# A change to a kernel

A Trainium2 kernel in Tile. Each change is traced through the code before it is run; then its result is given, and at the end why.

## The inputs

From the reference program:

~~~python
kernel_name = 'mk_decoder_postln_d2_seqx_r4_3867a3'
~~~

The reference program's inputs, by name, type and shape:

~~~text
x: float32 [4, 512, 512]
ctx_512: float32 [4, 512, 128]
L0_attn_Wq: float32 [512, 512]
L0_attn_bq: float32 [512]
L0_attn_Wk: float32 [512, 512]
L0_attn_bk: float32 [512]
L0_attn_Wv: float32 [512, 512]
L0_attn_bv: float32 [512]
L0_attn_Wo: float32 [512, 512]
L0_attn_bo: float32 [512]
L0_ffn_w_gate: float32 [2048, 512]
L0_ffn_w_up: float32 [2048, 512]
L0_ffn_w_down: float32 [512, 2048]
L1_attn_Wq: float32 [512, 512]
L1_attn_bq: float32 [512]
L1_attn_Wk: float32 [512, 512]
L1_attn_bk: float32 [512]
L1_attn_Wv: float32 [512, 512]
L1_attn_bv: float32 [512]
L1_attn_Wo: float32 [512, 512]
L1_attn_bo: float32 [512]
L1_xattn_Wq: float32 [128, 128]
L1_xattn_Wk: float32 [128, 128]
L1_xattn_gamma_raw: float32 []
L1_ffn_router_w: float32 [16, 512]
L1_ffn_router_bias: float32 [16]
L1_ffn_Wu: float32 [16, 512, 256]
L1_ffn_Wg: float32 [16, 512, 256]
L1_ffn_Wd: float32 [16, 256, 512]
L1_ffn_Su: float32 [1, 512, 512]
L1_ffn_Sg: float32 [1, 512, 512]
L1_ffn_Sd: float32 [1, 512, 512]
~~~

## The kernel

This version passes the check below. Parts that the changes do not touch are left out, as marked.

~~~python
import math
from contextlib import ExitStack, contextmanager, nullcontext
from itertools import chain, count
import numpy as np
import concourse.bass as bass
import concourse.tile as tile
from concourse import mybir
from concourse.bass import ts
from concourse.masks import make_causal_mask, make_identity
from concourse._compat import with_exitstack
F32 = mybir.dt.float32
BF16 = mybir.dt.bfloat16
U32 = mybir.dt.uint32
AF = mybir.ActivationFunctionType
ALU = mybir.AluOpType
AX = mybir.AxisListType
PSUM = bass.MemoryType.PSUM
P = 128
B, S, D = 4, 512, 512
NT = S // P
NK = D // P
NE = 16
NF = 2048
TOPK = max(1, int(S * 0.3))
NEG = -1e30
LOWEST = -3.4028235e38
LN_EPS = 1e-5
Q_EPS = 1e-5
MAGIC = 12582912.0
@with_exitstack
def decoder_kernel(ctx: ExitStack, tc: tile.TileContext, a: dict, out: bass.AP):
    nc = tc.nc
    V, A, G, T = nc.vector, nc.scalar, nc.gpsimd, nc.tensor
    const = ctx.enter_context(tc.tile_pool(name="const", bufs=1))
    small = ctx.enter_context(tc.tile_pool(name="small", bufs=4))
    ps = {}
    @contextmanager
    def psum(pairs, tps, mms):
        with tc.tile_pool(name="ps_sc", bufs=pairs, space=PSUM) as sc, tc.tile_pool(
            name="ps_tp", bufs=tps, space=PSUM
        ) as tp, tc.tile_pool(name="ps_mm", bufs=mms, space=PSUM) as mm:
            ps.update(sc=sc, tp=tp, mm=mm)
            yield
    def psum_pair():
        return ps["sc"].tile([P, 2, 512], F32, tag="sc", name="sc")
    def psum_tp(dt=F32, n=4):
        return ps["tp"].tile([P, n, P], dt, tag="tp", name="tp")
    def psum_mm():
        return ps["mm"].tile([P, 512], F32, tag="mm", name="mm")
    ident = const.tile([P, P], F32, tag="ident", name="ident")
    make_identity(nc, ident)
    ident16 = const.tile([P, P], BF16, tag="ident16", name="ident16")
    make_identity(nc, ident16)
    mask16 = const.tile([P, P], BF16, tag="mask16", name="mask16")
    make_causal_mask(nc, mask16, NEG)
    eps_t = const.tile([P, 1], F32, tag="eps", name="eps_t")
    G.memset(eps_t, LN_EPS)
    ones = const.tile([P, P], F32, tag="ones", name="ones")
    G.memset(ones, 1.0)
    had = const.tile([P, P], F32, tag="had", name="had")
    nc.sync.dma_start(had, a["hadamard"])
    iota_i = const.tile([P, NE], mybir.dt.int32, tag="iotai", name="iota_i")
    G.iota(iota_i, pattern=[[1, NE]], base=0, channel_multiplier=0)
    iota = const.tile([P, NE], F32, tag="iota", name="iota")
    V.tensor_copy(iota, iota_i)
    thr = const.tile([P, B * NT], F32, tag="thr", name="thr")
    ctx_parts = [tc.dram_tile([P, B * S], BF16, name=f"ctx_part{k}") for k in range(3)]
    X = []
    for b in range(B):
        xb = const.tile([P, NT, D], F32, tag=f"x{b}", name=f"x{b}")
        X.append(xb)
    def load_x(b):
        nc.sync.dma_start(
            X[b], a["x"][ts(b, S), :].rearrange("(t p) d -> p t d", p=P)
        )
    def layernorm(b, x=None):
        x = X[b] if x is None else x
        st = small.tile([P, NT, 6], F32, tag="bst", name="bst")
        mv = small.tile([P, NT, 2], F32, tag="bmv", name="bmv")
        for i in range(NT):
            V.bn_stats(st[:, i, :], x[:, i, :])
            V.bn_aggr(mv[:, i, :], st[:, i, :])
        sd = small.tile([P, NT], F32, tag="bsd", name="bsd")
        A.activation(sd, mv[:, :, 1], AF.Sqrt, bias=eps_t)
        rs = small.tile([P, NT], F32, tag="brs", name="brs")
        V.reciprocal(rs, sd)
        for i in range(NT):
            V.tensor_scalar(
                x[:, i, :], x[:, i, :], mv[:, i, 0:1], rs[:, i : i + 1],
                ALU.subtract, ALU.mult,
            )
    def transposed(b, dst, scale=None):
        for i in range(NT):
            tp = psum_tp()
            for c in range(NK):
                T.transpose(tp[:, c, :], X[b][:, i, ts(c, P)], ident)
            if i % 2:
                A.activation(dst[:, :, ts(i, P)], tp, AF.Copy, scale=scale or 1.0)
            elif scale is None:
                V.tensor_copy(dst[:, :, ts(i, P)], tp)
            else:
                V.tensor_scalar(dst[:, :, ts(i, P)], tp, scale, None, ALU.mult)
    def self_attention(pre, first, background=lambda: None):
        HD, NG, NJ = 32, 4, 4
        scale = 1.0 / math.sqrt(HD)
        with tc.tile_pool(name=pre + "w", bufs=1) as wp, tc.tile_pool(
            name=pre + "qkv", bufs=2
        ) as qp, tc.tile_pool(name=pre + "o", bufs=2) as po:
            w = {}
            bias = {}
            for k in "qkvo":
                if k in "qk":
                    bias[k] = wp.tile([P, NK], F32, tag="b" + k, name=pre + "b" + k)
                    nc.scalar.dma_start(bias[k], a[f"{pre}_attn_b{k}"])
                else:
                    bias[k] = wp.tile([P, D], F32, tag="b" + k, name=pre + "b" + k)
# ... lines 117 to 119 left out
                w[k] = wp.tile([P, NK, D], F32, tag="w" + k, name=pre + "w" + k)
# ... lines 121 to 123 left out
            ones16 = wp.tile([P, P], BF16, tag="ones16", name="ones16")
            G.memset(ones16, 1.0)
            PM = []
            VA = []
            for k in range(2):
                t = wp.tile([P, NT, NJ, 32], BF16, tag=f"pm{k}", name=f"pm{k}")
                G.memset(t, 0.0)
                PM.append(t)
                t = wp.tile([P, NT, 4 * NG, 2 * HD], F32, tag=f"va{k}", name=f"va{k}")
                G.memset(t, 1.0)
                VA.append(t)
            def project(b):
                xt = wp.tile([P, NK, S], F32, tag="xt", name="xt")
                if first:
                    nc.sync.dma_start(
                        xt, a["xT"][:, ts(b, S)].rearrange("(c p) t -> p c t", p=P)
                    )
                    load_x(b)
                else:
                    transposed(b, xt)
                G.tensor_tensor(
                    X[b], X[b], bias["o"].unsqueeze(1).to_broadcast([P, NT, D]), ALU.add
                )
                qT = qp.tile([P, NK, S], F32, tag="qT", name="qT")
                kT = qp.tile([P, NK, S], F32, tag="kT", name="kT")
                va = VA[b % 2]
                for f in range(NK):
                    pp = psum_pair()
                    for j, k in enumerate("qk"):
                        for c in range(NK):
                            T.matmul(
                                pp[:, j, :], w[k][:, c, ts(f, P)], xt[:, c, :],
                                start=(c == 0), stop=(c == NK - 1),
                            )
                    V.tensor_scalar(
                        qT[:, f, :], pp[:, 0, :], bias["q"][:, f : f + 1], scale,
                        ALU.add, ALU.mult,
                    )
                    A.activation(
                        kT[:, f, :], pp[:, 1, :], AF.Identity, bias=bias["k"][:, f : f + 1]
                    )
                    pv = psum_mm()
                    for c in range(NK):
                        T.matmul(
                            pv, xt[:, c, ts(f, P)], w["v"][:, c, :],
                            start=(c == 0), stop=(c == NK - 1),
                        )
                    V.tensor_tensor(
                        va[:, f, :, :HD], pv.rearrange("p (h e) -> p h e", e=HD),
                        bias["v"].rearrange("p (h e) -> p h e", e=HD), ALU.add,
                    )
                    yield qT, kT, va
            def maxima(g, i, qkv, nm):
                qT, kT, _ = qkv
                n = (i + 1) * P
                sc = [psum_pair() for _ in range(NJ // 2)]
                for r in range(NJ):
                    rows = slice(HD * r, HD * (r + 1))
                    T.matmul(
                        sc[r // 2][:, r % 2, :n], qT[rows, g, ts(i, P)], kT[rows, g, :n],
                        start=True, stop=False,
                    )
                for r in range(NJ):
                    T.matmul(
                        sc[r // 2][:, r % 2, n - P : n], ident16, mask16,
                        start=False, stop=True,
                    )
                for h in range(NJ // 2):
                    V.tensor_reduce(
                        nm[:, i, 2 * h : 2 * h + 2], sc[h][:, :, :n], AX.X, ALU.max, negate=True
                    )
            def parts(g, nm):
                pm = PM[g % 2]
                rest = po.tile([P, NT, NJ], F32, tag="rest", name="rest")
                V.tensor_copy(pm[:, :, :, 0], nm)
                V.tensor_tensor(rest, nm, pm[:, :, :, 0], ALU.subtract)
                V.tensor_copy(pm[:, :, :, 1], rest)
                V.tensor_tensor(rest, rest, pm[:, :, :, 1], ALU.subtract)
                V.tensor_copy(pm[:, :, :, 2], rest)
                tp = psum_tp(BF16)
                for i in range(NT):
                    T.transpose(tp[:, i, :], pm[:, i].rearrange("p j e -> p (j e)"), ident16)
                nmT = po.tile([P, S], BF16, tag="nmT", name="nmT")
                A.copy(nmT, tp.rearrange("p i t -> p (i t)"))
                return nmT
            def softmax(g, kb, qkv, nmT):
                qT, kT, _ = qkv
                q = slice(kb * P, S)
                n = S - kb * P
                p = po.tile([P, NJ, n], F32, tag=f"p{kb}", name=f"p{kb}", bufs=1)
                sc = [psum_pair() for _ in range(NJ // 2)]
                for r in range(NJ):
                    rows = slice(HD * r, HD * (r + 1))
                    T.matmul(
                        sc[r // 2][:, r % 2, :n], kT[rows, g, ts(kb, P)], qT[rows, g, q],
                        start=True, stop=False,
                    )
                for r in range(NJ):
                    rows = slice(32 * r, 32 * r + 3)
                    T.matmul(
                        sc[r // 2][:, r % 2, :n], ones16[rows], nmT[rows, q],
                        start=False, stop=False,
                    )
                for r in range(NJ):
                    T.matmul(sc[r // 2][:, r % 2, :P], mask16, ident16, start=False, stop=True)
                for h in range(NJ // 2):
                    A.activation(p[:, 2 * h : 2 * h + 2, :], sc[h][:, :, :n], AF.Exp)
                return p
            def values(g, o, pr, va, kbs):
                for kb in kbs:
                    for j in range(NJ):
                        cols = slice(64 * (j % 2), 64 * (j % 2 + 1))
                        T.matmul(
                            o[cols, j // 2, kb * P :], va[:, kb, NJ * g + j, :], pr[kb][:, j, :],
                            start=(kb == 0), stop=(kb == NT - 1),
                        )
                    background()
            def finish(g, oT, oc):
                for h in range(2):
                    tp = psum_tp()
                    for i in range(NT):
                        T.transpose(tp[:, i, :], oT[:, h, ts(i, P)], ident)
                    tv = tp.rearrange("p i (j e) -> p i j e", e=2 * HD)
                    ri = small.tile([P, NT, 2], F32, tag="ri", name="ri")
                    V.reciprocal(ri, tv[:, :, :, HD])
                    f = (NJ * g + 2 * h) * HD
                    V.tensor_tensor(
                        oc[:, :, f : f + 2 * HD].rearrange("p i (j e) -> p i j e", e=HD),
                        tv[:, :, :, :HD], ri.unsqueeze(3).to_broadcast([P, NT, 2, HD]), ALU.mult,
                    )
            def output(b, oc):
                for i in range(NT):
                    tp = psum_tp()
                    for c in range(NK):
                        T.transpose(tp[:, c, :], oc[:, i, ts(c, P)], ident)
                    ocT = po.tile([P, NK, P], F32, tag="ocT", name="ocT")
                    A.copy(ocT, tp)
                    pw = psum_mm()
                    for c in range(NK):
                        T.matmul(
                            pw, ocT[:, c, :], w["o"][:, c, :],
                            start=(c == 0), stop=(c == NK - 1),
                        )
                    V.tensor_tensor(X[b][:, i, :], pw, X[b][:, i, :], ALU.add)
                layernorm(b)
            total = B * NG
            for qkv in project(0):
                pass
            new, old, nmT, oT, oc = qkv, None, None, None, None
            for n in range(total + 1):
                b, g = divmod(n, NG)
                if g == 0 and n < total:
                    new = qkv
                    coming = project(b + 1) if b + 1 < B else iter(())
                pr = []
                nm = po.tile([P, NT, NJ], F32, tag="nm", name="nm")
                for i in range(NT):
                    if n < total:
                        maxima(g, i, new, nm)
                    if n:
                        pr.append(softmax((n - 1) % NG, i, old, nmT))
                    if i == 1 and oT is not None:
                        if n % NG == 2:
                            oc = po.tile([P, NT, D], F32, tag="oc", name="oc", bufs=1)
                        finish((n - 2) % NG, oT, oc)
                        if n % NG == 1:
                            output(n // NG - 1, oc)
                if n:
                    o = psum_pair()
                    values((n - 1) % NG, o, pr, old[2], range(NT // 2))
                if n < total:
                    nmT = parts(g, nm)
                if n:
                    values((n - 1) % NG, o, pr, old[2], range(NT // 2, NT))
                    oT = po.tile([P, 2, S], F32, tag="oT", name="oT")
                    V.tensor_copy(oT[:, 0, :], o[:, 0, :])
                    A.copy(oT[:, 1, :], o[:, 1, :])
                old = new
                qkv = next(coming, qkv)
            finish(NG - 1, oT, oc)
            output(B - 1, oc)
    def split_context(pool):
        for b in range(B):
            ct = pool.tile([P, S], F32, tag="ct", name="ct")
            nc.sync.dma_start(ct, a["ctxT"][:, ts(b, S)])
            G.tensor_scalar(ct, ct, 0.25, None, ALU.mult)
            for k in range(3):
                c = pool.tile([P, S], BF16, tag=f"ct{k}", name=f"ct{k}")
                G.tensor_copy(c, ct)
                nc.sync.dma_start(ctx_parts[k][:, ts(b, S)], c)
                if k < 2:
                    G.tensor_tensor(ct, ct, c, ALU.subtract)
            yield
    def cross_attention(background):
        HD, NG, NJ, NP = 16, 8, 4, 8
        KPART = (0, 1, 2, 0, 1, 2, 0, 1)
        with tc.tile_pool(name="ck", bufs=1) as kp, tc.tile_pool(
            name="cx", bufs=2
        ) as xp, tc.tile_pool(name="cpt", bufs=3) as pt, tc.tile_pool(
            name="co", bufs=2
        ) as po:
            KS, KL, VA, XL = [], [], [], []
            for k in range(2):
                KS.append(kp.tile([P, NG, S], BF16, tag=f"ks{k}", name=f"ks{k}"))
                t = kp.tile([P, NG, S], BF16, tag=f"kl{k}", name=f"kl{k}")
                G.memset(t, 1.0)
                KL.append(t)
                t = kp.tile([P, NT, NG, 32], F32, tag=f"va{k}", name=f"va{k}")
                G.memset(t, 1.0)
                VA.append(t)
            for k in range(3):
                t = kp.tile([P, NT, NJ, 32], BF16, tag=f"xl{k}", name=f"xl{k}")
                G.memset(t, 0.0)
                XL.append(t)
            def load(b):
                def part(k):
                    return ctx_parts[k][:, ts(b, S)].rearrange("(g d) t -> d g t", d=HD)
# ... lines 341 to 344 left out
                cv = xp.tile([P, NT, P], F32, tag="cv", name="cv")
# ... lines 346 to 351 left out
            def mine(n):
                b, g = divmod(n, NG)
                return X[b][:, :, g * NJ * HD : (g + 1) * NJ * HD].rearrange(
                    "p i (j e) -> p i j e", e=HD
                )
            def queries(n):
# ... lines 358 to 360 left out
                xs = xp.tile([P, NT, NJ, NP, HD], BF16, tag="xs", name="xs")
                rest = xp.tile([P, NT, NJ, HD], F32, tag="rest", name="rest")
# ... lines 363 to 370 left out
                qs = xp.tile([P, NJ, NT, P], BF16, tag="qs", name="qs", bufs=3)
# ... lines 372 to 383 left out
            def maxima(n, i, h, qs, nm):
                b, g = divmod(n, NG)
                sc = psum_pair()
                for j in range(2):
                    T.matmul(
                        sc[:, j, :], qs[:, 2 * h + j, i, :], KS[b % 2][:, g, :],
                        start=True, stop=True,
                    )
                V.tensor_reduce(
                    nm[:, i, 2 * h : 2 * h + 2], sc, AX.X, ALU.max, negate=True
                )
            def least(n, nm):
# ... lines 396 to 404 left out
                ql = xp.tile([P, NT * P], BF16, tag="ql", name="ql")
                V.tensor_copy(ql, tp.rearrange("p i t -> p (i t)"))
                return ql
            def softmax(n, kb, qs, ql):
                b, g = divmod(n, NG)
                p = pt.tile([P, NJ, S], F32, tag="p", name="p")
                sc = [psum_pair() for _ in range(NJ // 2)]
                for j in range(NJ):
                    T.matmul(
                        sc[j // 2][:, j % 2, :], KS[b % 2][:, g, ts(kb, P)],
                        qs[:, j].rearrange("p i t -> p (i t)"), start=True, stop=False,
                    )
                for j in range(NJ):
                    rows = slice(32 * j, 32 * (j + 1))
                    T.matmul(
                        sc[j // 2][:, j % 2, :], KL[b % 2][rows, g, ts(kb, P)], ql[rows],
                        start=False, stop=True,
                    )
                for h in range(NJ // 2):
                    A.activation(p[:, 2 * h : 2 * h + 2, :], sc[h], AF.Exp)
                return p
            def values(n, kb, o, p):
                b, g = divmod(n, NG)
                for j in range(NJ):
                    T.matmul(
                        o[32 * j : 32 * (j + 1), :], VA[b % 2][:, kb, g, :], p[:, j, :],
                        start=(kb == 0), stop=(kb == NT - 1),
                    )
                if kb == NT - 1:
                    oT = po.tile([P, S], F32, tag="oT", name="oT")
                    V.tensor_copy(oT, o)
                    return oT
            def finish(n, oT):
                b, g = divmod(n, NG)
                tp = psum_tp()
                for i in range(NT):
                    T.transpose(tp[:, i, :], oT[:, ts(i, P)], ident)
                tv = tp.rearrange("p i (j e) -> p i j e", e=32)
                ri = small.tile([P, NT, NJ], F32, tag="ri", name="ri")
                V.reciprocal(ri, tv[:, :, :, HD])
                oc = po.tile([P, NT, NJ, HD], F32, tag="oc", name="oc")
                V.tensor_tensor(
                    oc, tv[:, :, :, :HD],
                    ri.unsqueeze(3).to_broadcast([P, NT, NJ, HD]), ALU.mult,
                )
                G.tensor_tensor(mine(n), oc, mine(n), ALU.add)
                if g == NG - 1:
                    layernorm(b)
            total = B * NG
            q0, q1, ql, late = queries(0), None, None, None
            for n in range(total + 1):
                nm = po.tile([P, NT, NJ], F32, tag="nm", name="nm")
# ... lines 457 to 481 left out
    def ternary(pool, stage, name, rows, cols):
        src = a[name].rearrange("(c p) o -> p c o", p=P)
        nc_, step = rows // P, 1024
        q = pool.tile([P, nc_, cols], BF16, tag=name, name=name + "_q")
# ... lines 486 to 490 left out
        def load(p):
            shape = src[:, p[0], p[1]].shape
            w = stage.tile(list(shape), F32, tag="w", name="w")
            nc.scalar.dma_start(w, src[:, p[0], p[1]])
            return w
        def steps():
            part = small.tile([P, len(pieces)], F32, tag="wpart", name="wpart")
# ... lines 498 to 502 left out
            tot = small.tile([P, 1], F32, tag="wtot", name="wtot")
# ... lines 504 to 507 left out
            inv = small.tile([P, 1], F32, tag="winv", name="winv")
# ... lines 509 to 515 left out
        mean = pool.tile([P, 1], F32, tag=name + "m", name=name + "_m")
        return q, mean, steps()
    def quantized(x, t, q, c=1.0):
        m = small.tile([P, 1], F32, tag="qm", name="qm")
        V.tensor_reduce(m, x, AX.X, ALU.max, apply_absolute_value=True)
        V.tensor_scalar(m, m, c, Q_EPS, ALU.mult, ALU.max)
        r = small.tile([P, 1], F32, tag="qr", name="qr")
        V.reciprocal(r, m)
        V.tensor_scalar(r, r, 128.0, c, ALU.mult, ALU.mult)
        V.tensor_scalar(t, x, r, MAGIC, ALU.mult, ALU.add)
        V.tensor_scalar(q, t, MAGIC, 127.0, ALU.subtract, ALU.min)
        return m
    def ffn0(gate, up, down):
        NC = NF // P
        with tc.tile_pool(name="fx", bufs=2) as xp, tc.tile_pool(
            name="fh", bufs=2
        ) as hp, tc.tile_pool(name="fy", bufs=5) as yp:
            (wg, mg, _), (wu, mu, _), (wd, md, _) = gate, up, down
            def front(b, i):
                x = X[b][:, i, :]
                t = xp.tile([P, D], F32, tag="t", name="t")
                xq = xp.tile([P, D], BF16, tag="xq", name="xq")
# ... lines 538 to 541 left out
                xqT = xp.tile([P, NK, P], BF16, tag="xqT", name="xqT")
                V.tensor_copy(xqT, tp)
                sg = small.tile([P, 1], F32, tag="sg", name="sg")
                V.tensor_scalar(sg, m, mg, 1.0 / 128.0, ALU.mult, ALU.mult)
                su = small.tile([P, 1], F32, tag="su", name="su")
                V.tensor_scalar(su, m, mu, 1.0 / 128.0, ALU.mult, ALU.mult)
                y = yp.tile([P, NF], F32, tag="y", name="y")
                for f in range(NF // 512):
# ... lines 550 to 556 left out
                    g = hp.tile([P, 512], F32, tag="g", name="g")
                    A.activation(g, pp[:, 0, :], AF.Silu, scale=sg)
                    h = hp.tile([P, 512], F32, tag="h", name="h")
# ... lines 560 to 563 left out
                    hT = hp.tile([P, 4, P], F32, tag="hT", name="hT")
# ... lines 565 to 570 left out
            def back(b, i, y):
                x = X[b][:, i, :]
                k = P
                while k < NF:
                    z = yp.tile([P, NF], F32, tag="y", name="y")
# ... lines 576 to 580 left out
                t2 = yp.tile([P, NF], F32, tag="y", name="y")
                yq = hp.tile([P, NF], BF16, tag="yq", name="yq")
                m2 = quantized(y, t2, yq, float(np.float32(1.0 / np.sqrt(NF))))
                sd = small.tile([P, 1], F32, tag="sd", name="sd")
                V.tensor_scalar(sd, m2, md, 1.0 / 128.0, ALU.mult, ALU.mult)
                yqT = hp.tile([P, NC, P], BF16, tag="yqT", name="yqT")
# ... lines 587 to 607 left out
    class Similarities:
        def __init__(self, pool):
            self.pool, self.b = pool, None
            self.w = []
            for k in "qk":
                w = pool.tile([P, P], F32, tag="sw" + k, name="sw" + k)
                nc.sync.dma_start(w, a[f"L1_xattn_W{k}"])
                self.w.append(w)
        def tile(self, b, i):
            if self.b != b:
                self.b = b
                cT = self.pool.tile([P, S], F32, tag="scT", name="scT")
                nc.sync.dma_start(cT, a["ctxT"][:, ts(b, S)])
                self.qk = []
                for k in range(2):
                    ps = psum_tp().rearrange("p n t -> p (n t)")
                    T.matmul(ps, self.w[k], cT, start=True, stop=True)
                    t = self.pool.tile([P, S], F32, tag=f"sqk{k}", name=f"sqk{k}")
                    V.tensor_copy(t, ps)
                    self.qk.append(t)
            ps = psum_tp().rearrange("p n t -> p (n t)")
            T.matmul(ps, self.qk[0][:, ts(i, P)], self.qk[1], start=True, stop=True)
            s = self.pool.tile([P, S], F32, tag="sim", name="sim")
            A.activation(s, ps, AF.Copy, scale=float(np.float32(1.0 / (math.sqrt(32.0) * 4))))
            return s
    def select(sims, b, i):
        s = sims.tile(b, i)
        for n in range((TOPK - 1) // 8 + 1):
            m8 = small.tile([P, 8], F32, tag="m8", name="m8")
            V.max(m8, s)
            if n < (TOPK - 1) // 8:
                V.match_replace(s, m8, s, LOWEST)
                yield
        k = (TOPK - 1) % 8
        V.tensor_copy(thr[:, b * NT + i : b * NT + i + 1], m8[:, k : k + 1])
    def mix_adjacency():
        with tc.tile_pool(name="sims3", bufs=1) as sp, tc.tile_pool(name="adj", bufs=2) as ap:
            sims = Similarities(sp)
            gam = sp.tile([P, 1], F32, tag="gam", name="gam")
            nc.sync.dma_start(gam, a["gamma"].partition_broadcast(P))
            A.activation(gam, gam, AF.Sigmoid)
            half = sp.tile([P, 1], F32, tag="half", name="half")
            V.tensor_scalar(half, gam, 0.5, None, ALU.mult)
            rest = sp.tile([P, 1], F32, tag="rest", name="rest")
            V.tensor_scalar(rest, gam, -1.0, 2.0, ALU.mult, ALU.add)
            for b in range(B):
                adj = ap.tile([P, NT, S], F32, tag="adj", name="adj")
                for i in range(NT):
                    s = sims.tile(b, i)
                    sg = ap.tile([P, S], F32, tag="sg", name="sg")
# ... lines 658 to 662 left out
                for i in range(NT):
# ... lines 664 to 666 left out
                    u = ap.tile([P, S], F32, tag="u", name="u")
# ... lines 668 to 674 left out
    def experts():
        F = 256
        TT = B * NT
        NB = (2 * B * S + NE * (P - 1)) // P
        NS = 3
        LS = -(-NB // NS)
        NBP = NS * LS
        xs = tc.dram_tile([NBP * P, D], F32, name="xs")
        ys = tc.dram_tile([NBP * P, D], F32, name="ys")
        with tc.tile_pool(name="mx", bufs=1) as xp, tc.tile_pool(
            name="mw", bufs=1
        ) as wp, tc.tile_pool(name="mh", bufs=3) as hp:
            acc = [
                xp.tile([P, NT, D], F32, tag=f"acc{b}", name=f"acc{b}") for b in range(2)
# ... lines 689 to 696 left out
            rw = xp.tile([P, NK, NE], F32, tag="rw", name="rw")
            nc.sync.dma_start(rw, a["router_w"].rearrange("(c p) e -> p c e", p=P))
            rb = xp.tile([P, NE], F32, tag="rb", name="rb")
            nc.sync.dma_start(rb, a["router_bias"].partition_broadcast(P))
            swu = xp.tile([P, NK, 2 * F], F32, tag="swu", name="swu")
            nc.sync.dma_start(swu, a["Su"].rearrange("(c p) f -> p c f", p=P))
            swg = xp.tile([P, NK, 2 * F], F32, tag="swg", name="swg")
            nc.sync.dma_start(swg, a["Sg"].rearrange("(c p) f -> p c f", p=P))
            swd = xp.tile([P, 2 * F // P, D], F32, tag="swd", name="swd")
            nc.sync.dma_start(swd, a["Sd"].rearrange("(c p) o -> p c o", p=P))
            ones16 = xp.tile([P, P], BF16, tag="ones16", name="ones16")
            G.memset(ones16, 1.0)
            lower = xp.tile([P, P], BF16, tag="lower", name="lower")
# ... lines 710 to 713 left out
            jidx_i = xp.tile([1, NBP], mybir.dt.int32, tag="jidxi", name="jidx_i")
            G.iota(jidx_i, pattern=[[1, NBP]], base=0, channel_multiplier=0)
            jidx = xp.tile([1, NBP], F32, tag="jidx", name="jidx")
            V.tensor_copy(jidx, jidx_i)
            oh = [xp.tile([P, TT, NE], F32, tag=f"oh{k}", name=f"oh{k}") for k in range(2)]
            sel16 = xp.tile([P, TT, NE], BF16, tag="sel16", name="sel16")
            wt = [xp.tile([P, TT], F32, tag=f"wt{k}", name=f"wt{k}") for k in range(2)]
            xT = []
            def route(b):
                pl = psum_mm()
                lg = hp.tile([P, NT, NE], F32, tag="lg", name="lg")
# ... lines 725 to 731 left out
                nm = small.tile([P, NT], F32, tag="rm", name="rm")
                V.tensor_reduce(nm, lg, AX.X, ALU.max)
                ex = hp.tile([P, NT, NE], F32, tag="ex", name="ex")
# ... lines 735 to 741 left out
                for i in range(NT):
                    t = b * NT + i
                    m8 = small.tile([P, 8], F32, tag="rm8", name="rm8")
                    V.max(m8, lg[:, i, :])
                    ix = small.tile([P, 8], U32, tag="rix", name="rix")
                    V.max_index(ix, m8, lg[:, i, :])
                    fx = small.tile([P, 8], F32, tag="rfx", name="rfx")
# ... lines 749 to 755 left out
                for k in range(2):
                    pk = hp.tile([P, NT, NE], F32, tag="pk", name="pk")
                    V.tensor_tensor(pk, oh[k][:, tb, :], ex, ALU.mult)
                    V.tensor_reduce(wt[k][:, tb], pk, AX.X, ALU.add)
                den = small.tile([P, NT], F32, tag="rden", name="rden")
# ... lines 761 to 764 left out
            def shared(b, acc):
                for half in range(2):
                    h = hp.tile([P, F // P, S], F32, tag="sh", name="sh", bufs=2)
                    for f in range(F // P):
# ... lines 769 to 776 left out
                        s = hp.tile([P, S], F32, tag="ss", name="ss", bufs=2)
# ... lines 778 to 789 left out
            for b in range(B):
                t = xp.tile([P, NK, S], F32, tag=f"xT{b}", name=f"xT{b}")
# ... lines 792 to 810 left out
            nb = xp.tile([P, NE], F32, tag="nb", name="nb")
# ... lines 812 to 814 left out
            end = xp.tile([P, NE], F32, tag="end", name="end")
# ... lines 816 to 818 left out
            first = xp.tile([P, NE], F32, tag="first", name="first")
            V.tensor_tensor(first, end, nb, ALU.subtract)
            V.tensor_scalar(first, first, float(P), None, ALU.mult)
            row = xp.tile([P, TT, NE], F32, tag="row", name="row")
# ... lines 823 to 826 left out
            for k in range(2):
                r = xp.tile([P, TT, NE], F32, tag="prow", name="prow", bufs=2)
                V.tensor_tensor(r, row, oh[k], ALU.mult)
                pf = xp.tile([P, TT], F32, tag=f"pf{k}", name=f"pf{k}")
                V.tensor_reduce(pf, r, AX.X, ALU.add)
                pi = xp.tile([P, TT], U32, tag=f"pi{k}", name=f"pi{k}")
# ... lines 833 to 840 left out
            eb = xp.tile([1, NBP], F32, tag="eb", name="eb")
            V.tensor_reduce(eb, cmp, AX.X, ALU.add)
            V.tensor_scalar(eb, eb, NE - 1.0, None, ALU.min)
            ebi = xp.tile([1, NBP], mybir.dt.int32, tag="ebi", name="ebi")
            V.tensor_copy(ebi, eb)
            new = xp.tile([1, NBP], F32, tag="new", name="new")
            V.tensor_tensor(new[:, 1:], eb[:, 1:], eb[:, : NBP - 1], ALU.not_equal)
            newi = xp.tile([1, NBP], mybir.dt.int32, tag="newi", name="newi")
# ... lines 849 to 858 left out
            wug = [wp.tile([P, NK, 2, F], F32, tag=f"wug{s}", name=f"wug{s}") for s in range(NS)]
            wd = [wp.tile([P, F // P, D], F32, tag=f"wd{s}", name=f"wd{s}") for s in range(NS)]
            last = None
            for k in range(LS):
                for s in range(NS):
# ... lines 864 to 880 left out
                    xb = hp.tile([P, D], F32, tag="xb", name="xb")
# ... lines 882 to 885 left out
                    xbT = hp.tile([P, NK, P], F32, tag="xbT", name="xbT")
# ... lines 887 to 893 left out
                    sl = hp.tile([P, F], F32, tag="sl", name="sl")
                    A.activation(sl, pp[:, 0, :F], AF.Silu)
                    h = hp.tile([P, F], F32, tag="h", name="h")
# ... lines 897 to 900 left out
                    hT = hp.tile([P, F // P, P], F32, tag="hT", name="hT")
# ... lines 902 to 907 left out
                    yb = hp.tile([P, D], F32, tag="yb", name="yb")
# ... lines 909 to 912 left out
            for b in range(B):
                for i in range(NT):
                    t = b * NT + i
                    for k in range(2):
                        y = hp.tile([P, D], F32, tag="yg", name="yg", bufs=4)
# ... lines 918 to 927 left out
    def selecting(batches, pool, before=()):
        sims = Similarities(pool)
        steps = chain(
            before, chain.from_iterable(select(sims, b, i) for b in batches for i in range(NT))
        )
        return steps, lambda: [next(steps, None) for _ in range(3)]
    with tc.tile_pool(name="sims", bufs=1) as mp:
        selection, background = selecting((0, 1), mp, split_context(mp))
        with psum(3, 1, 1):
# ... lines 937 to 939 left out
    with tc.tile_pool(name="tern", bufs=1) as qp:
        with tc.tile_pool(name="tst", bufs=2) as sp, psum(3, 1, 1):
# ... lines 942 to 945 left out
            def quantize():
                if next(calls) % 2:
                    next(weights, None)
# ... lines 949 to 953 left out
    with tc.tile_pool(name="sims2", bufs=1) as mp:
        selection, background = selecting((2, 3), mp)
        with psum(3, 1, 1):
# ... lines 957 to 987 left out
def kernel(**inputs):
# ... lines 989 to 993 left out
    for name, v in arrays.items():
        dt = mybir.dt.from_np(v.dtype)
        aps[name] = nc.dram_tensor(f"in_{name}", v.shape, dt, kind="ExternalInput").ap()
    out = nc.dram_tensor("out_0", (B, S, D), F32, kind="ExternalOutput").ap()
# ... lines 998 to 1003 left out
~~~

## The check

Each version is built for the chip and then run in the instruction-level simulator with its race detector on. The run must end, and the outputs must be finite and agree with the reference within bounds. A version can fail by a data race, a semaphore race, a deadlock, NaN or inf, wrong values, a read of memory that it has not written, or a refusal by the build. The simulator fills memory that was never written with NaN and refuses most reads of bytes that still belong to an earlier tile. Tile gives a tile its slot at its first write; tiles of one tag take their slots in the order in which the code first writes them, while other ready work may be reordered; a deadlock over slots is found when the kernel is built.

## Change 1, to the kernel above

~~~diff
--- before.py
+++ after.py
@@ -100,12 +100,31 @@
                 V.tensor_copy(dst[:, :, ts(i, P)], tp)
             else:
                 V.tensor_scalar(dst[:, :, ts(i, P)], tp, scale, None, ALU.mult)
+    def in_order():
+        last = []
+        def pinned(op):
+            def call(*args, **kw):
+                ins = op(*args, **kw)
+                if last:
+                    tc.add_manual_dep(
+                        ins.ins, last[0].name,
+                        mybir.DependencyInfo(
+                            mybir.DependencyClass.NoSync, mybir.DependencyReason.DATA
+                        ),
+                        reason="in_order",
+                    )
+                last[:] = [ins.ins]
+            return call
+        return pinned(T.matmul), pinned(T.transpose)
     def self_attention(pre, first, background=lambda: None):
         HD, NG, NJ = 32, 4, 4
         scale = 1.0 / math.sqrt(HD)
         with tc.tile_pool(name=pre + "w", bufs=1) as wp, tc.tile_pool(
             name=pre + "qkv", bufs=2
-        ) as qp, tc.tile_pool(name=pre + "o", bufs=2) as po:
+        ) as qp, tc.tile_pool(name=pre + "o", bufs=2) as po, tc.tile_pool(
+            name=pre + "ps", bufs=1, space=PSUM
+        ) as pso:
+            multiply, transpose = in_order()
             w = {}
             bias = {}
             for k in "qkvo":
@@ -132,7 +151,8 @@
                 t = wp.tile([P, NT, 4 * NG, 2 * HD], F32, tag=f"va{k}", name=f"va{k}")
                 G.memset(t, 1.0)
                 VA.append(t)
-            def project(b):
+            qkv = {}
+            def project(b, bank):
                 xt = wp.tile([P, NK, S], F32, tag="xt", name="xt")
                 if first:
                     nc.sync.dma_start(
@@ -140,60 +160,67 @@
                     )
                     load_x(b)
                 else:
-                    transposed(b, xt)
+                    for i in range(NT):
+                        tp = psum_tp()
+                        for c in range(NK):
+                            transpose(tp[:, c, :], X[b][:, i, ts(c, P)], ident)
+                        (A.copy if i % 2 else V.tensor_copy)(xt[:, :, ts(i, P)], tp)
+                        yield True
                 G.tensor_tensor(
                     X[b], X[b], bias["o"].unsqueeze(1).to_broadcast([P, NT, D]), ALU.add
                 )
                 qT = qp.tile([P, NK, S], F32, tag="qT", name="qT")
                 kT = qp.tile([P, NK, S], F32, tag="kT", name="kT")
                 va = VA[b % 2]
+                qkv[b] = qT, kT, va
                 for f in range(NK):
-                    pp = psum_pair()
-                    for j, k in enumerate("qk"):
+                    for k in "qkv":
+                        pp = bank()
                         for c in range(NK):
-                            T.matmul(
-                                pp[:, j, :], w[k][:, c, ts(f, P)], xt[:, c, :],
-                                start=(c == 0), stop=(c == NK - 1),
+                            if k == "v":
+                                multiply(
+                                    pp, xt[:, c, ts(f, P)], w["v"][:, c, :],
+                                    start=(c == 0), stop=(c == NK - 1),
+                                )
+                            else:
+                                multiply(
+                                    pp, w[k][:, c, ts(f, P)], xt[:, c, :],
+                                    start=(c == 0), stop=(c == NK - 1),
+                                )
+                            if c == 1:
+                                yield False
+                        if k == "q":
+                            V.tensor_scalar(
+                                qT[:, f, :], pp, bias["q"][:, f : f + 1], scale,
+                                ALU.add, ALU.mult,
                             )
-                    V.tensor_scalar(
-                        qT[:, f, :], pp[:, 0, :], bias["q"][:, f : f + 1], scale,
-                        ALU.add, ALU.mult,
-                    )
-                    A.activation(
-                        kT[:, f, :], pp[:, 1, :], AF.Identity, bias=bias["k"][:, f : f + 1]
-                    )
-                    pv = psum_mm()
-                    for c in range(NK):
-                        T.matmul(
-                            pv, xt[:, c, ts(f, P)], w["v"][:, c, :],
-                            start=(c == 0), stop=(c == NK - 1),
-                        )
-                    V.tensor_tensor(
-                        va[:, f, :, :HD], pv.rearrange("p (h e) -> p h e", e=HD),
-                        bias["v"].rearrange("p (h e) -> p h e", e=HD), ALU.add,
-                    )
-                    yield qT, kT, va
-            def maxima(g, i, qkv, nm):
-                qT, kT, _ = qkv
-                n = (i + 1) * P
-                sc = [psum_pair() for _ in range(NJ // 2)]
-                for r in range(NJ):
-                    rows = slice(HD * r, HD * (r + 1))
-                    T.matmul(
-                        sc[r // 2][:, r % 2, :n], qT[rows, g, ts(i, P)], kT[rows, g, :n],
+                        elif k == "k":
+                            A.activation(
+                                kT[:, f, :], pp, AF.Identity, bias=bias["k"][:, f : f + 1]
+                            )
+                        else:
+                            V.tensor_tensor(
+                                va[:, f, :, :HD], pp.rearrange("p (h e) -> p h e", e=HD),
+                                bias["v"].rearrange("p (h e) -> p h e", e=HD), ALU.add,
+                            )
+                        yield True
+            def maxima(n, i, h, nm):
+                qT, kT, _ = qkv[n // NG]
+                g, m = n % NG, (i + 1) * P
+                sc = psum_pair()
+                for j in range(2):
+                    rows = slice(HD * (2 * h + j), HD * (2 * h + j + 1))
+                    multiply(
+                        sc[:, j, :m], qT[rows, g, ts(i, P)], kT[rows, g, :m],
                         start=True, stop=False,
                     )
-                for r in range(NJ):
-                    T.matmul(
-                        sc[r // 2][:, r % 2, n - P : n], ident16, mask16,
-                        start=False, stop=True,
-                    )
-                for h in range(NJ // 2):
-                    V.tensor_reduce(
-                        nm[:, i, 2 * h : 2 * h + 2], sc[h][:, :, :n], AX.X, ALU.max, negate=True
-                    )
-            def parts(g, nm):
-                pm = PM[g % 2]
+                for j in range(2):
+                    multiply(sc[:, j, m - P : m], ident16, mask16, start=False, stop=True)
+                V.tensor_reduce(
+                    nm[:, i, 2 * h : 2 * h + 2], sc[:, :, :m], AX.X, ALU.max, negate=True
+                )
+            def parts(n, nm):
+                pm = PM[n % 2]
                 rest = po.tile([P, NT, NJ], F32, tag="rest", name="rest")
                 V.tensor_copy(pm[:, :, :, 0], nm)
                 V.tensor_tensor(rest, nm, pm[:, :, :, 0], ALU.subtract)
@@ -202,106 +229,142 @@
                 V.tensor_copy(pm[:, :, :, 2], rest)
                 tp = psum_tp(BF16)
                 for i in range(NT):
-                    T.transpose(tp[:, i, :], pm[:, i].rearrange("p j e -> p (j e)"), ident16)
+                    transpose(tp[:, i, :], pm[:, i].rearrange("p j e -> p (j e)"), ident16)
                 nmT = po.tile([P, S], BF16, tag="nmT", name="nmT")
                 A.copy(nmT, tp.rearrange("p i t -> p (i t)"))
                 return nmT
-            def softmax(g, kb, qkv, nmT):
-                qT, kT, _ = qkv
-                q = slice(kb * P, S)
-                n = S - kb * P
-                p = po.tile([P, NJ, n], F32, tag=f"p{kb}", name=f"p{kb}", bufs=1)
-                sc = [psum_pair() for _ in range(NJ // 2)]
-                for r in range(NJ):
-                    rows = slice(HD * r, HD * (r + 1))
-                    T.matmul(
-                        sc[r // 2][:, r % 2, :n], kT[rows, g, ts(kb, P)], qT[rows, g, q],
+            def softmax(n, kb, h, nmT, p):
+                qT, kT, _ = qkv[n // NG]
+                g, q, m = n % NG, slice(kb * P, S), S - kb * P
+                sc = psum_pair()
+                for j in range(2):
+                    rows = slice(HD * (2 * h + j), HD * (2 * h + j + 1))
+                    multiply(
+                        sc[:, j, :m], kT[rows, g, ts(kb, P)], qT[rows, g, q],
                         start=True, stop=False,
                     )
-                for r in range(NJ):
-                    rows = slice(32 * r, 32 * r + 3)
-                    T.matmul(
-                        sc[r // 2][:, r % 2, :n], ones16[rows], nmT[rows, q],
-                        start=False, stop=False,
-                    )
-                for r in range(NJ):
-                    T.matmul(sc[r // 2][:, r % 2, :P], mask16, ident16, start=False, stop=True)
-                for h in range(NJ // 2):
-                    A.activation(p[:, 2 * h : 2 * h + 2, :], sc[h][:, :, :n], AF.Exp)
-                return p
-            def values(g, o, pr, va, kbs):
-                for kb in kbs:
-                    for j in range(NJ):
-                        cols = slice(64 * (j % 2), 64 * (j % 2 + 1))
-                        T.matmul(
-                            o[cols, j // 2, kb * P :], va[:, kb, NJ * g + j, :], pr[kb][:, j, :],
-                            start=(kb == 0), stop=(kb == NT - 1),
-                        )
-                    background()
-            def finish(g, oT, oc):
-                for h in range(2):
-                    tp = psum_tp()
-                    for i in range(NT):
-                        T.transpose(tp[:, i, :], oT[:, h, ts(i, P)], ident)
-                    tv = tp.rearrange("p i (j e) -> p i j e", e=2 * HD)
-                    ri = small.tile([P, NT, 2], F32, tag="ri", name="ri")
-                    V.reciprocal(ri, tv[:, :, :, HD])
-                    f = (NJ * g + 2 * h) * HD
-                    V.tensor_tensor(
-                        oc[:, :, f : f + 2 * HD].rearrange("p i (j e) -> p i j e", e=HD),
-                        tv[:, :, :, :HD], ri.unsqueeze(3).to_broadcast([P, NT, 2, HD]), ALU.mult,
-                    )
+                for j in range(2):
+                    rows = slice(32 * (2 * h + j), 32 * (2 * h + j) + 3)
+                    multiply(sc[:, j, :m], ones16[rows], nmT[rows, q], start=False, stop=False)
+                for j in range(2):
+                    multiply(sc[:, j, :P], mask16, ident16, start=False, stop=True)
+                A.activation(p[:, 2 * h : 2 * h + 2, :], sc[:, :, :m], AF.Exp)
+            def values(n, kb, h, o, p):
+                va = qkv[n // NG][2]
+                for j in range(2):
+                    multiply(
+                        o[64 * j : 64 * (j + 1), h, kb * P :],
+                        va[:, kb, NJ * (n % NG) + 2 * h + j, :], p[:, 2 * h + j, :],
+                        start=(kb == 0), stop=(kb == NT - 1),
+                    )
+            def finish(n, h, oT, oc):
+                tp = psum_tp()
+                for i in range(NT):
+                    transpose(tp[:, i, :], oT[:, h, ts(i, P)], ident)
+                tv = tp.rearrange("p i (j e) -> p i j e", e=2 * HD)
+                ri = small.tile([P, NT, 2], F32, tag="ri", name="ri")
+                V.reciprocal(ri, tv[:, :, :, HD])
+                f = (NJ * (n % NG) + 2 * h) * HD
+                V.tensor_tensor(
+                    oc[:, :, f : f + 2 * HD].rearrange("p i (j e) -> p i j e", e=HD),
+                    tv[:, :, :, :HD], ri.unsqueeze(3).to_broadcast([P, NT, 2, HD]), ALU.mult,
+                )
             def output(b, oc):
+                x = X[b]
+                mv = small.tile([P, NT, 2], F32, tag="bmv", name="bmv")
                 for i in range(NT):
                     tp = psum_tp()
                     for c in range(NK):
-                        T.transpose(tp[:, c, :], oc[:, i, ts(c, P)], ident)
+                        transpose(tp[:, c, :], oc[:, i, ts(c, P)], ident)
                     ocT = po.tile([P, NK, P], F32, tag="ocT", name="ocT")
                     A.copy(ocT, tp)
+                    yield True
                     pw = psum_mm()
                     for c in range(NK):
-                        T.matmul(
+                        multiply(
                             pw, ocT[:, c, :], w["o"][:, c, :],
                             start=(c == 0), stop=(c == NK - 1),
                         )
-                    V.tensor_tensor(X[b][:, i, :], pw, X[b][:, i, :], ALU.add)
-                layernorm(b)
+                        if c == 1:
+                            yield False
+                    V.tensor_tensor(x[:, i, :], pw, x[:, i, :], ALU.add)
+                    st = small.tile([P, 6], F32, tag="bst1", name="bst1")
+                    V.bn_stats(st, x[:, i, :])
+                    V.bn_aggr(mv[:, i, :], st)
+                sd = small.tile([P, NT], F32, tag="bsd", name="bsd")
+                A.activation(sd, mv[:, :, 1], AF.Sqrt, bias=eps_t)
+                rs = small.tile([P, NT], F32, tag="brs", name="brs")
+                V.reciprocal(rs, sd)
+                for i in range(NT):
+                    V.tensor_scalar(
+                        x[:, i, :], x[:, i, :], mv[:, i, 0:1], rs[:, i : i + 1],
+                        ALU.subtract, ALU.mult,
+                    )
+                yield True
             total = B * NG
-            for qkv in project(0):
+            queue, now = [], []
+            def dense():
+                if not now and queue:
+                    now.append(queue[0])
+                if now:
+                    at_end = next(now[0], None)
+                    if at_end is None:
+                        queue.remove(now.pop())
+                        dense()
+                    elif at_end:
+                        now.clear()
+            for _ in project(0, lambda: psum_pair()[:, 0, :]):
                 pass
-            new, old, nmT, oT, oc = qkv, None, None, None, None
+            nm, late, oT, oc = None, None, None, None
             for n in range(total + 1):
-                b, g = divmod(n, NG)
-                if g == 0 and n < total:
-                    new = qkv
-                    coming = project(b + 1) if b + 1 < B else iter(())
-                pr = []
-                nm = po.tile([P, NT, NJ], F32, tag="nm", name="nm")
-                for i in range(NT):
-                    if n < total:
-                        maxima(g, i, new, nm)
+                g = n % NG
+                if g == 0 and n // NG + 1 < B:
+                    queue.append(project(n // NG + 1, psum_mm))
+                old, nm = nm, po.tile([P, NT, NJ], F32, tag="nm", name="nm")
+                for i in range(NT):
+                    p = None
                     if n:
-                        pr.append(softmax((n - 1) % NG, i, old, nmT))
-                    if i == 1 and oT is not None:
-                        if n % NG == 2:
-                            oc = po.tile([P, NT, D], F32, tag="oc", name="oc", bufs=1)
-                        finish((n - 2) % NG, oT, oc)
-                        if n % NG == 1:
-                            output(n // NG - 1, oc)
-                if n:
-                    o = psum_pair()
-                    values((n - 1) % NG, o, pr, old[2], range(NT // 2))
-                if n < total:
-                    nmT = parts(g, nm)
-                if n:
-                    values((n - 1) % NG, o, pr, old[2], range(NT // 2, NT))
-                    oT = po.tile([P, 2, S], F32, tag="oT", name="oT")
-                    V.tensor_copy(oT[:, 0, :], o[:, 0, :])
-                    A.copy(oT[:, 1, :], o[:, 1, :])
-                old = new
-                qkv = next(coming, qkv)
-            finish(NG - 1, oT, oc)
-            output(B - 1, oc)
+                        p = po.tile([P, NJ, S - i * P], F32, tag=f"p{i}", name=f"p{i}", bufs=1)
+                    for h in range(2):
+                        if n < total:
+                            maxima(n, i, h, nm)
+                        dense()
+                        if n and i == 0 and h == 0:
+                            nmT = parts(n - 1, old)
+                        elif i == 0 and late:
+                            values(*late[0], 0, *late[1])
+                            values(*late[0], 1, *late[1])
+                            oT = po.tile([P, 2, S], F32, tag="oT", name="oT")
+                            V.tensor_copy(oT[:, 0, :], late[1][0][:, 0, :])
+                            A.copy(oT[:, 1, :], late[1][0][:, 1, :])
+                        elif i and n:
+                            softmax(n - 1, i, h, nmT, p)
+                            values(*late[0], h, *late[1])
+                        if i == 1 and n > 1:
+                            if g == 2 and h == 0:
+                                oc = po.tile([P, NT, D], F32, tag="oc", name="oc", bufs=1)
+                            finish(n - 2, h, oT, oc)
+                            if g == 1 and h == 1:
+                                queue.insert(0, output(n // NG - 1, oc))
+                    if n:
+                        if i == 0:
+                            o = pso.tile([P, 2, S], F32, tag="o", name="o")
+                            for h in range(2):
+                                softmax(n - 1, 0, h, nmT, p)
+                        late = (n - 1, i), (o, p)
+                        background()
+                if g == NG - 1:
+                    while any(s is not None for s in (next(iter(queue), None),)):
+                        dense()
+            for h in range(2):
+                values(*late[0], h, *late[1])
+            oT = po.tile([P, 2, S], F32, tag="oT", name="oT")
+            V.tensor_copy(oT[:, 0, :], late[1][0][:, 0, :])
+            A.copy(oT[:, 1, :], late[1][0][:, 1, :])
+            for h in range(2):
+                finish(total - 1, h, oT, oc)
+            for _ in output(B - 1, oc):
+                pass
     def split_context(pool):
         for b in range(B):
             ct = pool.tile([P, S], F32, tag="ct", name="ct")
@@ -933,7 +996,7 @@
         return steps, lambda: [next(steps, None) for _ in range(3)]
     with tc.tile_pool(name="sims", bufs=1) as mp:
         selection, background = selecting((0, 1), mp, split_context(mp))
-        with psum(3, 1, 1):
+        with psum(2, 1, 1):
             self_attention("L0", True, background)
             for _ in selection:
                 pass
@@ -953,7 +1016,7 @@
             ffn0(*ffn)
     with tc.tile_pool(name="sims2", bufs=1) as mp:
         selection, background = selecting((2, 3), mp)
-        with psum(3, 1, 1):
+        with psum(2, 1, 1):
             self_attention("L1", False, background)
             for _ in selection:
                 pass
~~~

### Trace

1. The hunks, in order.
 - New `in_order()` wraps `T.matmul` and `T.transpose`, with a NoSync edge from each to the one before.
 - `self_attention` opens `pso` (PSUM, bufs=1, tag `o`).
 - `project(b, bank)` becomes a fine-grained generator. It fills `qkv[b]`, and uses `bank()` for q, k and v alike.
 - `maxima`, `parts`, `softmax`, `values` and `finish` work per `n` and `h`, with one pair each.
 - `output` becomes a generator with inline layernorm (new tag `bst1`).
 - The loop gains `queue`, `now`, `dense()` and `late`, with a drain at `g == NG - 1`.
 - `psum(3, 1, 1)` becomes `psum(2, 1, 1)` twice.
 - Tags `qT`/`kT` stay at bufs=2, `xt` and `oc` at 1, `tp` and `mm` at 1.

2. PSUM space. Pairs take 2 × 2 banks, tp 4·128·4 = 2048 B is 1 bank, mm is 1 bank, and `o` is [P, 2, 512] fp32, 2 banks. 4+1+1+2 = 8, exactly the 8 banks. It fits.

3. Does the wrapper make a cycle by itself? `tc.add_manual_dep(ins.ins, last[0].name, ...)` names the later instruction as the one that carries the dependency and the earlier by name. Read that way it fixes TensorE order to program order. Both wrappers share one `last`, so every matmul and transpose of the attention is in a single chain. No cycle arises from this alone.

4. Accumulation groups. In `maxima` each `sc[:, j, :]` is its own bank: start on the first matmul, the mask added with `start=False`. In `values`, `o[64j:64j+64, h, kb*P:]` covers two different quadrant pairs per j and one bank per h, and kb == 0 comes first. Between kb steps, only other banks are written. Start flags are sound. The 0:64 and 64:128 column halves are in disjoint quadrants.

5. First trips. n=0: `project(0, ...)` has run to its end with pairs. `queue=[project(1)]`. Maxima run 8 times, with 8 `dense()` calls. qT(1) takes the second slot of tag `qT`, so its first write waits for no slot. At n=1, `parts(0, old)` precedes the first softmax. `late` is None at i=0, so both later branches are skipped, then `late = (0, 0), (o, p)`. At n=2, i=0, h=1 the last values of n=0 run and oT is made before `finish(0, ...)` at i=1. `o` of n=2 is first written at i=1, after the copies out of the former `o`. These are ordered well.

6. End of n=3: g == 3, so the `while` loop calls `dense()` until `queue` is empty. project(1) is complete, and `now` is empty too, since `queue.remove(now.pop())` clears it.

7. n=4 by hand, L0. `queue.append(project(2, psum_mm))`. Does project(2) touch a slot still in use? Tag `qT` has bufs=2: qT(0) and qT(1) hold both slots, so qT(2) needs qT(0) released. Iteration n=4 calls `softmax(n - 1, ...)` = softmax(3), with `qkv[3 // 4]` = qkv[0], for i=0..3. So qT(0) and kT(0) are read until n=4, i=3, h=1.

8. The dense calls at n=4. Call 1 (i=0, h=0): xt load, `pp = bank()`, q matmuls c=0,1, `yield False`. Call 2 (i=0, h=1): c=2,3, then `V.tensor_scalar(qT[:, f, :], pp, ...)`, the first write of qT(2). Call 3 (i=1, h=0): the k chain takes a new `pp` from tag `mm`, bufs=1. That slot is free only once call 2's `V.tensor_scalar` has read the old `pp`.

9. Follow the waits. The `V.tensor_scalar` waits for qT(0)'s slot, whose release depends on all its accessors, softmax(3, 3, 1) among them. Those matmuls stand behind call 3's k matmuls in the pinned TensorE chain. The k matmul waits for the `mm` slot, hence for the `V.tensor_scalar`. The ring closes: V write of qT(2) → softmax(3, i≥1) → k matmul → `mm` slot → V write. Without the pin the scheduler could have pulled the softmax ahead; `last[:] = [ins.ins]` forbids it.

10. Did the former code do the same? There `coming = project(b + 1)` was made at g == 0, but its first `next(coming, qkv)` stood at the end of the iteration, after all of softmax(n-1). Starting it inside the iteration is new.

11. The same in L1: four transposing yields use calls 1–4, q uses 5 and 6, and the k chain comes at call 7 (i=3, h=0), still ahead of `softmax(3, 3, 0)`. The ring forms there as well.

12. VA. At n=4 the v write for f=0 comes at call 6 (i=2, h=1) into VA[0]. Values for kb=0 of n=3 were issued at i=1. f=1 would come in n=5 at call 12, after the last values at n=5, i=0. Program order is right here, so no wrong values from this tile.

13. Tag `oc`, bufs=1. output(0) is inserted at n=5, i=1, h=1. Dense calls left before `finish(4, 0, ...)` at n=6, i=1, h=0: four in n=5 (i=2,3), three in n=6. output(0) needs three calls per i, and its i=3 transposes of oc(0) come at its tenth call. So `finish(4, 0)` first writes oc(1) while oc(0) has readers later in the chain. That V write holds the sole `tp` slot, which the later pinned transposes need. This is a second ring of the same sort, met later.

14. Weighing. The first ring rests on bufs=2 for `qT`, bufs=1 for `mm` and the pinned TensorE order; no schedule avoids it, and it precedes any run. A slot cycle is found at the build. Space, flags and VA order give nothing earlier. The forecast is a deadlock over slots, at qT(2) in L0, with `oc` as a second one behind it.

Verdict before the run: it deadlocks (chance of passing: 4 in 100).

### Result

The version deadlocked.

~~~text
DeadlockException: Deadlock detected!
Tile xt_2003 (needed by I-2004, InstDMACopy from kernel.py::158) is waiting for a slot of tag 'xt' (without tag= or offset=, a tile's tag is its name) of pool 'L0w' (bufs=1); all of that tag's slots are held by xt_1012.
Tile qT_1016 (needed by I-1042, InstTensorScalarPtr from kernel.py::193) is waiting for a slot of tag 'qT' (without tag= or offset=, a tile's tag is its name) of pool 'L0qkv' (bufs=2); all of that tag's slots are held by qT_154, qT_239.
Tile mm_1083 (needed by I-1084, InstMatmult from kernel.py::107) is waiting for a slot of tag 'mm' (without tag= or offset=, a tile's tag is its name) of pool 'ps_mm' (bufs=1); all of that tag's slots are held by mm_1018.
If the tiles on a line above must be live at the same time, raise bufs= for their tag or give some of them another tag.
  line 1061, in kernel: with tile.TileContext(nc) as tc:
~~~

## Trying a fix

Step 9 found it: qT_1016, project(2)'s, waits on qT_154 and qT_239, keeping mm_1018 from releasing for mm_1083; xt_2003 merely queues behind xt_1012. The repair must start project only after the previous batch's last softmax is issued; appending after iteration g == 0 needs no extra space.

~~~diff
--- before.py
+++ after.py
@@ -319,6 +319,4 @@
             for n in range(total + 1):
                 g = n % NG
-                if g == 0 and n // NG + 1 < B:
-                    queue.append(project(n // NG + 1, psum_mm))
                 old, nm = nm, po.tile([P, NT, NJ], F32, tag="nm", name="nm")
                 for i in range(NT):
@@ -354,4 +352,6 @@
                         late = (n - 1, i), (o, p)
                         background()
+                if g == 0 and n // NG + 1 < B:
+                    queue.append(project(n // NG + 1, psum_mm))
                 if g == NG - 1:
                     while any(s is not None for s in (next(iter(queue), None),)):
~~~

project(2) now starts at n=5, after softmax(3, 3, 1); the drain at n=7 still completes it. output yields twice per i, so its i=3 transposes fall in its seventh call, at n=6, i=1, h=0, just before finish writes the next oc. Four project calls before the insertion leave now empty in L0 and L1. That margin is exact, with no spare call; space is unchanged. A pass is likely. Chance of passing: 88 in 100.

The patched version passed the check.

The patch cures the fault: the pins and both `bufs` counts stay, and the build and run pass, though not on a chip. It gives up as overlap the eight `dense()` calls of each of n=0, n=4 and n=8, where the queue is now empty. "previous batch's" holds only if it is counted from the loop, which is at batch 1 at n=4: softmax(3) is batch 0's, two before `project(2)`. "must start" is too strong: only the pinned matmuls that wait on the first `qT` write, from the k chain on, need to stand behind that softmax. SBUF space aside, which L0 lacks for either, a third slot for both `qT` and `kT` would break this ring too; one for `qT` alone would leave the same ring at the first `kT` write. Both L0 and L1 use the moved lines.

## Why change 1 failed

The deciding rule comes from the code and the message: a slot is freed by its last accessor, and the pins fix TensorE's order. A slot write must therefore not wait on a read that stands, in that order, behind a matmul that itself waits on the write. Before the change two things protected these lines: `next(coming, qkv)` ran after all of an iteration's softmax calls, and no pin kept the scheduler from taking ready matmuls first.

On a chip. The build stops while the instructions are being ordered, so no program exists and nothing reaches a chip.

The trace in hindsight. The forecast was right, and steps 7 to 9 decided it. Step 1 is too broad in "work per `n` and `h`, with one pair each": `parts(n, nm)` takes no `h`, and of the five only `maxima` and `softmax` take a pair; the forecast does not rest on it. Step 13 is false: "output(0) needs three calls per i" and "at its tenth call". There are two yields per i inside the loop, and the call that finishes one i also issues the next i's transposes, so the i=3 transposes come at call 7. Four calls in n=5 and three in n=6 make 7, and the seventh precedes `finish(4, 0, ...)`. No `oc` ring forms. Step 14's "with `oc` as a second one behind it" falls with it. The patched version keeps this count, and its pass agrees. Step 11's L1 ring recounts correctly, but the build stopped in L0 before it. No step rested on left-out lines.

To carry over. When prefetch work is moved earlier into a loop whose TensorE order is pinned, find the last reader of the slot that its first write needs, and check that no pinned matmul waiting on that write, here through the single `mm` slot, stands before that reader. Count a generator's calls by its yields, since one call can span two loop trips.
